# A change to a kernel

A Trainium2 kernel in raw Bass. Each change is traced through the code before it is run; then its result is given, and at the end why.

## The inputs

From the reference program:

~~~python
kernel_name = 'mk_adaln_d1_jaxref_r4_5ee368'
~~~

The reference program's inputs, by name, type and shape:

~~~text
L0_attn_x: float32 [4, 512, 512]
L0_attn_wq: float32 [512, 3072]
L0_attn_wkv_a: float32 [512, 192]
L0_attn_wkv_b: float32 [128, 4096]
L0_attn_wo: float32 [2048, 512]
L0_ffn_wa: float32 [512, 16]
L0_ffn_rg: float32 [16, 512, 256]
L0_ffn_rgb: float32 [16, 256]
L0_ffn_rw1: float32 [16, 512, 256]
L0_ffn_rb1: float32 [16, 256]
L0_ffn_rw2: float32 [16, 256, 512]
L0_ffn_rb2: float32 [16, 512]
L0_ffn_sg: float32 [2, 512, 256]
L0_ffn_sgb: float32 [2, 256]
L0_ffn_sw1: float32 [2, 512, 256]
L0_ffn_sb1: float32 [2, 256]
L0_ffn_sw2: float32 [2, 256, 512]
L0_ffn_sb2: float32 [2, 512]
L0_c: float32 [4, 512]
L0_wmod: float32 [512, 3072]
~~~

## The kernel

This version passes the check below. Parts that the changes do not touch are left out, as marked.

~~~python
from contextlib import ExitStack
import numpy as np
import concourse.bass as bass
from concourse import mybir
ALU = mybir.AluOpType
ACT = mybir.ActivationFunctionType
AX = mybir.AxisListType
F32 = mybir.dt.float32
F32R = mybir.dt.float32r
BF16 = mybir.dt.bfloat16
I32 = mybir.dt.int32
U32 = mybir.dt.uint32
B, S, D = 4, 512, 512
H, NOPE, ROPE, VD, LORA = 16, 128, 64, 128, 128
E, SH, F = 16, 2, 256
P = 128
DC = D // P
FC = F // P
TB = S // P
NT = B * TB
# ... lines 21 to 25 left out
TOP = 2
PB = P
# ... lines 28 to 31 left out
    def __init__(self, eng, sem, base=0):
        self.eng, self.sem, self.base, self.n = eng, sem, base, 0
    def after(self, ins):
        ins.then_inc(self.sem, 1)
        self.wait()
# ... lines 37 to 39 left out
class Kernel:
# ... lines 41 to 45 left out
        self.mod_d = d("mod_d", [B, VECS * D], F32)
# ... lines 47 to 61 left out
    def sb(self, name, shape, dt, ctx=None):
        return (ctx or self.ctx).enter_context(self.nc.sbuf_tensor(name, shape, dt))
    def ps(self, name, shape, dt, ctx):
        return ctx.enter_context(self.nc.psum_tensor(name, shape, dt))
    def sem(self, name):
        self.sems.append(self.nc.alloc_semaphore(name=name))
        return self.sems[-1]
# ... lines 69 to 82 left out
        sb = lambda n, s, d: K.sb(n, s, d, ctx)
# ... lines 84 to 94 left out
        ch = Chain(dve, self.dch, b * (2 * TB))
# ... lines 96 to 128 left out
        self.K = K
# ... lines 130 to 153 left out
        sb = lambda n, s, d: K.sb(n, s, d, ctx)
# ... lines 155 to 166 left out
def stage_front(K, N, X, A, W, modcol):
    nc = K.nc
    NQ = H * ROPE
    NC = LORA + ROPE
# ... lines 171 to 180 left out
    with ExitStack() as ctx:
        sb = lambda n, s, d: K.sb(n, s, d, ctx)
# ... lines 183 to 206 left out
        pr = pc[0:B, 1]
# ... lines 208 to 352 left out
        def scalar(act):
            def h_high(b, c):
                v = b % 2
                act.wait_ge(x_t, b * DC + c + 1)
                if c == 0:
                    act.wait_ge(mc_ok, b + 1)
                act.wait_ge(out_h[v], b // 2 * 16 + 16)
                nc.scalar.activation(hT[v][:, c, 0], px[:, c % 2], ACT.Identity, bias=mc[:, v, 0, c:c + 1],
                                     scale=mc[:, v, 1, c:c + 1]).then_inc(h_hi, 1)
# ... lines 362 to 365 left out
            def take(h):
                act.wait_ge(tr, h + 1)
                nc.scalar.activation(W.wqT[:, :], pw, ACT.Copy).then_inc(ev, 1)
                nc.scalar.activation(W.kvT[:, :], pm[:, 0:KVD], ACT.Copy).then_inc(ev, 1)
            def high(h):
# ... lines 371 to 398 left out
            for e in range(2):
                part = wcst[:, :, LORA + e:NC:2]
# ... lines 401 to 439 left out
        def vector(dve):
# ... lines 441 to 455 left out
            def low(h):
# ... lines 457 to 516 left out
            for e in range(2):
                part = wcst[:, :, LORA + e:NC:2]
# ... lines 519 to 563 left out
        def tensor(pe):
            def x_trans(b, c):
                if b or c >= 2:
                    pe.wait_ge(h_full, b * DC + c - 1)
                for t in range(TB):
                    m = nc.tensor.transpose(px[:, c % 2, t * P:(t + 1) * P], xs[b % 2][:, t, c * P:(c + 1) * P], K.ident[:, :])
                m.then_inc(x_t, 1)
# ... lines 571 to 672 left out
class SecondNorm:
    def __init__(self, K, ctx):
        self.K = K
        sb = lambda n, s, d: K.sb(n, s, d, ctx)
# ... lines 677 to 703 left out
        K = self.K
# ... lines 705 to 708 left out
        K, nc, tt = self.K, self.K.nc, self.K.nc.gpsimd.tensor_tensor
        ch = self.chain
# ... lines 711 to 765 left out
    def last_modulated(self, dve, h, v, op, n, done=None):
        for i in range(TB):
            dve.wait_ge(self.dch, n * TB + i + 1)
            ins = self.K.nc.vector.tensor_tensor(h[:, i], h[:, i], self.rows[:, v], op).then_inc(self.dch, 1)
        if done is not None:
            dve.wait_ge(self.dch, (n + 2) * TB)
            dve.sem_inc(done, 1)
# ... lines 773 to 789 left out
def stage_attention(K, N, X, A, front, rotated, mask_z):
# ... lines 791 to 797 left out
    with ExitStack() as ctx:
        sb = lambda n, s, d: K.sb(n, s, d, ctx)
# ... lines 800 to 803 left out
        pr = [prs[:, i * (i + 1) // 2 * P:(i + 1) * (i + 2) // 2 * P] for i in range(TB)]
# ... lines 805 to 874 left out
        with nc.Block() as block:
            @block.sync
            def _(sp):
# ... lines 878 to 945 left out
            def _(pool):
# ... lines 947 to 992 left out
            def _(act):
# ... lines 994 to 998 left out
                def shares(g):
                    act.wait_ge(rc, g + 1)
                    for i in range(TB):
                        nc.scalar.activation(pr[i], pr[i], ACT.Copy, scale=rinv[:, i:i + 1]).then_inc(nr, 1)
# ... lines 1003 to 1044 left out
            def _(dve):
# ... lines 1046 to 1114 left out
            def _(pe):
# ... lines 1116 to 1189 left out
def stage_ffn(K, N, w1):
    nc = K.nc
    NU = SH * FC
    LAST = B - 1
    RS = 3
    XS = 4
    NA = 8
# ... lines 1197 to 1202 stand in the diff
        w2 = sb("s_w2", [P, SH, FC, 2, D], F32R)
        ring1 = sb("s_ring1", [P, B, DC, 2, S], F32R)
        ring2 = sb("s_ring2", [P, RS, FC, 2, D], F32R)
        hT = ring1
        yT = ring2[:, 1:RS].rearrange("p r f s n -> p (r f) s n")
# ... lines 1208 to 1211 left out
        with ExitStack() as own:
            lt = sb("s_lt", [2 * E, S], F32, own)
        oh = sb("s_oh", [P, XS, P], F32R)
        with ExitStack() as own:
            hx = sb("s_hx", [P, 2, TB, D], F32, own)
# ... lines 1217 to 1223 stand in the diff
        waf = sb("s_waf", [P, DC, E], F32)
        wa = sb("s_wa", [P, DC, P], F32R)
        two = sb("s_two", [2 * E, E], F32)
        wt = sb("s_wt", [P, TOP, NT], F32)
        pos = sb("s_pos", [P, TOP, NT], I32)
# ... lines 1229 to 1232 left out
        tri, ones = sb("s_tri", [P, P], BF16), sb("s_ones", [P, P], BF16)
        mb = sb("s_mb", [P, NT, E], BF16)
        m1, m2, mt = sb("s_m1", [P, NT], F32), sb("s_m2", [P, NT], F32), sb("s_mt", [P, NT], F32)
# ... lines 1236 to 1239 left out
        h3 = N.h
# ... lines 1241 to 1245 left out
        af, oh1, oh2, t1 = (wide(n) for n in range(4))
# ... lines 1247 to 1250 left out
        by_tile = lambda a: a.rearrange("p (k t) -> p k t", t=NT)
        rk, low, high = (by_tile(flat_of(n)) for n in range(3))
        rki = by_tile(flat_of(3)).bitcast(I32)
        own = flat_of(4)
        ids = flat_of(5)[:, 0:NT]
        hots = free[:, NT * E:3 * NT * E].rearrange("p (n e) -> p n e", e=E)
        prod = free[:, 3 * NT * E:5 * NT * E].rearrange("p (n e) -> p n e", e=E)
        spots = hx[:, :, :, :].rearrange("p s t n -> p (s t n)").bitcast(F32R).rearrange("p (m n) -> p m n", n=P)
        takes = ring2[:, 0].rearrange("p f s n -> p (f s n)")[:, 0:TOP * NT * NK].rearrange("p (m n) -> p m n", n=NK)
# ... lines 1260 to 1262 left out
        rev = small[:, 0:E]
        before = small[:, E:E + E * E].rearrange("p (e f) -> p e f", f=E)
        blk, blk1 = (small[:, E + E * E:E + E * E + n] for n in (NBLK, NK))
        line = small[:, NS - P:NS]
# ... lines 1267 to 1275 stand in the diff
        pl = K.ps("s_pl", [P, S], F32, ctx)
        pr, pn = pl[:, NT * E:2 * NT * E], pl[:, 0:E]
        py = pl[:, 0:FC * PB]
        pgf = pg[:, :, :, :].rearrange("p a b n -> p (a b) n")
        final = {LAST: [po[:, 0], po[:, 1], px[:, :], pl[:, :]], 2: [pg[:, 0, 0], pg[:, 0, 1], pg[:, 1, 0], pg[:, 1, 1]]}
        sem = lambda n: K.sem("s_" + n)
# ... lines 1282 to 1284 left out
        h3_ok, acc_free, base3 = sem("h3_ok"), sem("acc_free"), sem("base3")
        bias_t, bias_ok, wa_hi, wa_ok = sem("bias_t"), sem("bias_ok"), sem("wa_hi"), sem("wa_ok")
        x_t, h_hi, h_lo = sem("x_t"), sem("h_hi"), sem("h_lo")
        lg, lt_ok, lg_t, wa_zero = sem("lg"), sem("lt_ok"), sem("lg_t"), sem("wa_zero")
        gate, up, ge, y_ok, y_hi, y_lo = sem("gate"), sem("up"), sem("ge"), sem("y_ok"), sem("y_hi"), sem("y_lo")
        sh_o, so_ok, base_ok = sem("sh_o"), sem("so_ok"), sem("base_ok")
        dch, sig, mb_ok, ranks, zero = sem("dch"), sem("sig"), sem("mb_ok"), sem("ranks"), sem("zero")
        rk_ok, spots_ok, takes_ok, taken, token_ok = sem("rk_ok"), sem("spots_ok"), sem("takes_ok"), sem("taken"), sem("token_ok")
        tab_ok, h3_out, last_ok = sem("tab_ok"), sem("h3_out"), sem("last_ok")
# ... lines 1294 to 1300 stand in the diff
        r_in, s_in, g4_in = many("r_in", NT), {0: sem("s_in0"), 2: sem("s_in2")}, sem("g4_in")
        late_out, late_in = sem("late_out"), sem("late_in")
# ... lines 1303 to 1306 left out
        def blocks(eng, step):
# ... lines 1308 to 1312 left out
            for j in (JL - 1, JL):
                for u in range(XS):
                    if j * XS + u < NBLK:
                        step(j, u)
        def left(j, u, n):
# ... lines 1318 to 1324 stand in the diff
                def rows(b, s):
                    sp.dma_start(hx[:, s], K.h2_d[b * S:(b + 1) * S].rearrange("(t p) n -> p t n", p=P)).then_inc(hx_in[s], 16)
                def weights(dst1, dst2, e, s1, s2):
                    if dst1 is not None:
# ... lines 1329 to 1335 left out
                def gbs(b):
                    sp.dma_start(gbr[:, :], K.mod_d[b:b + 1, 5 * D:6 * D].broadcast_to([P, D])).then_inc(gb_in, 16)
# ... lines 1338 to 1387 left out
                sp.wait_ge(so_ok, 2 * TB)
# ... lines 1389 to 1401 left out
                with sp.Fori(1, E // RS) as i:
                    for s in range(RS):
# ... lines 1404 to 1416 stand in the diff
                    sp.wait_ge(y_out[v], 16 * ((NBLK - v + 1) // 2))
                sp.wait_ge(r_in[turns[AHEAD - 1]], 32)
# ... lines 1419 to 1422 left out
                for i in range(NA):
                    sp.wait_ge(o_out[i], 16 * (NT // NA))
            @block.gpsimd
            def _(pool):
# ... lines 1427 to 1442 stand in the diff
                                            ).then_inc(x_in[k % XS], 16)
                def store(k):
                    pool.wait_ge(yo_ok, k + 1)
                    pool.dma_start(K.y_d[k * PB:(k + 1) * PB, :], yo[:, k % 2]).then_inc(y_out[k % 2], 16)
# ... lines 1447 to 1450 left out
                pool.wait_ge(bs_ok, 1)
# ... lines 1452 to 1472 left out
            def _(act):
                def h_high(b, c):
                    act.wait_ge(x_t, turn(c, b) + 1)
                    nc.scalar.activation(hT[:, b, c, 0], spot(c, b), ACT.Copy).then_inc(h_hi, 1)
# ... lines 1477 to 1480 left out
                def gelu(b, m):
                    n = place_of[b] * NU + m
                    act.wait_ge(gate, n + 1)
                    if m >= 2 or place_of[b] == B - 1:
                        act.wait_ge(y_lo, n - 1)
                    elif b:
                        act.wait_ge(base_ok, place_of[b] * TB - 1 + m)
                    nc.scalar.activation(ys[:, m % 2], pg[:, m % 2, 0], ACT.Gelu, bias=bT[:, m % FC, m // FC:m // FC + 1]).then_inc(ge, 1)
# ... lines 1489 to 1498 stand in the diff
                act.wait_ge(wa_zero, 1)
                nc.scalar.activation(wa[:, :, 0:E], waf[:, :, :], ACT.Copy).then_inc(wa_hi, 1)
                act.wait_ge(bias_ok, 1)
                for m in range(2):
                    gelu(0, m)
                    h_high(1 + m, 0)
                    h_high(1 + m, 1)
                    y_high(0, m)
                    h_high(1 + m, 2)
# ... lines 1508 to 1526 stand in the diff
                    nc.scalar.activation(oh[:, u], sel[:, bass.ds(k, 1)].broadcast_to([P, P]), ACT.Copy).then_inc(oh_ok, 1)
# ... lines 1528 to 1534 stand in the diff
                                     ACT.Copy).then_inc(bs_hi, 1)
                act.wait_ge(tab_ok, 1)
# ... lines 1537 to 1539 left out
                def step(j, u):
# ... lines 1541 to 1550 left out
                    nc.scalar.activation(y2[:, u % 2], pg[:, u % 2, 0, 0:F], ACT.Gelu).then_inc(eg, 1)
                    act.wait_ge(et, k + 1)
                    if not past(j, u, 1):
                        act.wait_ge(bs_ok, 1)
                    nc.scalar.activation(eT[:, u % 2, 0], py.rearrange("p (f n) -> p f n", f=FC), ACT.Copy).then_inc(e_hi, 1)
                blocks(act, step)
                def scaled(i):
                    t = turns[i]
                    act.wait_ge(r_in[t], 32)
                    if i >= NA:
                        act.wait_ge(o_out[i % NA], 16)
                    nc.scalar.activation(at[:, i % NA], got[i % NG][:, i % (NG // 2) * TOP], ACT.Copy, scale=wt[:, 0, t:t + 1]).then_inc(a_ok, 1)
                act.wait_ge(oo, NBLK)
                for m in range(NU):
                    gelu(LAST, m)
# ... lines 1566 to 1583 stand in the diff
                    dve.wait_ge(h_hi, turn(c, b) + 1)
                    tt_(hT[:, b, c, 1], spot(c, b), hT[:, b, c, 0].bitcast(F32), ALU.subtract).then_inc(h_lo, 1)
                def times(b, m):
                    n = place_of[b] * NU + m
                    dve.wait_ge(up, n + 1)
                    dve.wait_ge(ge, n + 1)
                    v.scalar_tensor_tensor(out=ys[:, m % 2], in0=pg[:, m % 2, 1], scalar=bT[:, m % FC, SH + m // FC:SH + m // FC + 1],
                                           in1=ys[:, m % 2], op0=ALU.add, op1=ALU.mult).then_inc(y_ok, 1)
                def y_low(b, m):
                    dve.wait_ge(y_hi, place_of[b] * NU + m + 1)
                    tt_(yT[:, m, 1], ys[:, m % 2], yT[:, m, 0].bitcast(F32), ALU.subtract).then_inc(y_lo, 1)
                def update(b, t):
# ... lines 1596 to 1599 left out
                    dve.wait_ge(sh_o, n + 1)
                    tt_(ys[:, t % 2], po[:, t % 2], gbr[:, :], ALU.mult).then_inc(so_ok, 1)
                    dve.wait_ge(so_ok, n + 1)
                    tt_(bt[:, t], bt[:, t], ys[:, t % 2], ALU.add).then_inc(base_ok, 1)
                def constants_():
# ... lines 1605 to 1635 stand in the diff
                    ch.after(v.tensor_scalar(cnti[:, 1], cnti[:, 0], PB.bit_length() - 1, None, ALU.logical_shift_right))
                    ch.after(v.tensor_copy(nb[:, :], cnti[:, 1]))
                    ch.after(tt_(tt, before, nb[:, :].unsqueeze(1).broadcast_to([P, E, E]), ALU.mult))
                    ch.after(v.tensor_reduce(first[:, :], tt, AX.X, ALU.add))
                def blocks_of():
                    ch.after(tt_(prod, hots, first[:, :].unsqueeze(1).broadcast_to([P, TOP * NT, E]), ALU.mult))
                    ch.after(v.tensor_reduce(own, prod, AX.X, ALU.add))
                    ch.after(tt_(own, own, flat_of(2), ALU.add))
                    for k in range(TOP):
# ... lines 1645 to 1671 stand in the diff
                    ch.after(v.tensor_scalar(be1[:, :], bef[:, 0], 1.0, None, ALU.add))
                    ch.after(v.scalar_tensor_tensor(out=slot[:, :], in0=bef[:, 1], scalar=-float(RS), in1=bef[:, 0],
                                                    op0=ALU.mult, op1=ALU.add))
                    ch.after(v.tensor_scalar(row[:, 1:2], row[:, 0:1], -32.0, None, ALU.add))
# ... lines 1676 to 1682 stand in the diff
                    h_low(0, c)
                dve.wait_ge(wa_hi, 1)
                tt_(wa[:, :, E:2 * E], waf[:, :, :], wa[:, :, 0:E].bitcast(F32), ALU.subtract).then_inc(wa_ok, 1)
# ... lines 1686 to 1689 left out
                v.tensor_copy(bT[:, :, :], po[:, 0, 0:FC * 2 * SH].rearrange("p (f a) -> p f a", f=FC)).then_inc(bias_ok, 1)
# ... lines 1691 to 1702 left out
                h_low(2, 0)
                h_low(2, 1)
                times(0, 1)
                y_low(0, 1)
# ... lines 1707 to 1747 stand in the diff
                        ALU.subtract).then_inc(x_lo, 1)
                def rows(k, j, u):
                    dve.wait_ge(oo, k + 1)
                    if not isinstance(j, int) or j > 0:
# ... lines 1752 to 1758 stand in the diff
                    update(1, t)
                    if t == 2:
                        x_low(0, 0)
                def step(j, u):
# ... lines 1763 to 1766 left out
                    tt_(y2[:, u % 2], pg[:, u % 2, 0, F:2 * F], y2[:, u % 2], ALU.mult).then_inc(em, 1)
                    if past(j, u, 1):
                        rows(k - 1, (j * 2 + (u - 1) // 2) * 16, u + 1)
# ... lines 1770 to 1776 stand in the diff
                        N.last_base(ch, h3, gbr, u)
                        if u == TB - 1:
                            dve.sem_inc(base3, 1)
                blocks(dve, step)
                rows(NBLK - 1, (NBLK - 1) // 2 * 16, NBLK - 1)
                done = [0]
                def combine(its, shared=False):
                    n = done[0]
                    for i in its:
                        t = turns[i]
                        dve.wait_ge(a_ok, i + 1)
                        v.scalar_tensor_tensor(out=at[:, i % NA], in0=got[i % NG][:, i % (NG // 2) * TOP + 1], scalar=wt[:, 1, t:t + 1],
                                               in1=at[:, i % NA], op0=ALU.mult, op1=ALU.add).then_inc(cch, 1)
                    for k, i in enumerate(its):
                        dve.wait_ge(cch, n + k + 1)
                        tt_(at[:, i % NA], at[:, i % NA], gb4[:, turns[i] // TB], ALU.mult).then_inc(cch, 1)
# ... lines 1793 to 1799 left out
                def finish(its):
                    n = done[0]
                    for i in its:
                        b, t = turns[i] // TB, turns[i] % TB
                        dve.wait_ge(sh_o, place_of[b] * TB + t + 1)
                        dve.wait_ge(cch, n)
                        tt_(total[b][:, t], final[b][t], gb4[:, b], ALU.mult).then_inc(cch, 1)
                    for k, i in enumerate(its):
                        b, t = turns[i] // TB, turns[i] % TB
                        dve.wait_ge(cch, n + k + 1)
                        tt_(at[:, i % NA], at[:, i % NA], total[b][:, t], ALU.add).then_inc(o_ok, 1)
                    done[0] = n + len(its)
                dve.wait_ge(g4_in, 16 * B)
                dve.wait_ge(base3, 1)
                for m in range(NU):
# ... lines 1815 to 1834 stand in the diff
            def _(pe):
                def x_trans(b, c):
                    n = turn(c, b)
                    if n >= 6:
                        pe.wait_ge(h_lo, n if b == LAST and c else n - 1)
                    src = N.h if b in (0, LAST) else hx[:, b % 2]
                    for t in range(TB):
                        m = nc.tensor.transpose(spot(c, b)[:, t * P:(t + 1) * P], src[:, t, c * P:(c + 1) * P], K.ident[:, :])
                    m.then_inc(x_t, 1)
                def router(b):
                    pe.wait_ge(h_lo, turn(DC - 1, b) + 1)
                    if b:
                        pe.wait_ge(lt_ok, b)
                    dst = px[:, :] if b == LAST else po[:, 0]
                    for c in range(DC):
                        for s_ in range(2):
                            m = nc.tensor.matmul(dst, wa[:, c], hT[:, b, c, s_], start=c + s_ == 0, stop=c + s_ == DC)
                    m.then_inc(lg, 1)
                def by_token(b):
                    pe.wait_ge(lt_ok, b + 1)
                    for t in range(TB):
# ... lines 1856 to 1862 stand in the diff
                    if a == 0 and n >= 2:
                        pe.wait_ge(y_ok, n - 1)
                    if b == 0:
                        pe.wait_ge(sw1_in[e], 16)
                    o = slice(a * F + f * P, a * F + (f + 1) * P)
                    for c in range(DC):
                        if b == 0 and m == 0 and a == 0:
                            pe.wait_ge(h_lo, c + 1)
# ... lines 1871 to 1876 stand in the diff
                    q = slice(t * P, (t + 1) * P)
                    split3(nc, po[:, t % 2], [(yT[:, m, 0, q], yT[:, m, 1, q], w2[:, m // FC, m % FC, 0], w2[:, m // FC, m % FC, 1])
                                              for m in range(NU)]).then_inc(sh_o, 1)
                def part(b, t, ms, dst=None):
                    for m in ms:
                        q = slice(t * P, (t + 1) * P)
                        o, y, w = po[:, t % 2] if dst is None else dst, yT[:, m, :, q], w2[:, m // FC, m % FC]
                        nc.tensor.matmul(o, y[:, 0], w[:, 0], start=m == 0, stop=False)
                        nc.tensor.matmul(o, y[:, 0], w[:, 1], start=False, stop=False)
# ... lines 1886 to 1895 stand in the diff
                        if t == 0 and between is not None:
                            between()
                    pe.wait_ge(y_lo, b * NU + NU)
                    for t in range(2):
                        part(b, t, [NU - 1]).then_inc(sh_o, 1)
                def closing(b):
# ... lines 1902 to 1905 left out
                    for t in range(2):
                        if b == 2:
                            pe.wait_ge(y_ok, n + 3)
                        if t == 0:
                            pe.wait_ge(y_lo, n + NU - 1)
                        part(b, t, range(NU - 1), final[b][t])
                    pe.wait_ge(y_lo, n + NU)
                    for t in range(2):
                        part(b, t, [NU - 1], final[b][t]).then_inc(sh_o, 1)
                    if b == 2:
# ... lines 1916 to 1934 stand in the diff
                pe.wait_ge(K.rows_in, 16)
                for c in range(DC):
                    x_trans(0, c)
                for m in range(2):
# ... lines 1939 to 1950 left out
                    x_trans(1 + m, 3)
                pe.wait_ge(wa_ok, 1)
                pe.wait_ge(bias_ok, 1)
# ... lines 1954 to 1997 stand in the diff
                        pe.wait_ge(x_lo, k)
                    for c in range(DC):
                        m = nc.tensor.transpose(px[:, c * P:(c + 1) * P], xg[:, u % XS, c * P:(c + 1) * P], K.ident[:, :])
# ... lines 2001 to 2021 left out
                def out(k, u, e, s):
# ... lines 2023 to 2029 left out
                    nc.tensor.matmul(po[:, u % 2], oh[:, u], bs[:, 1], start=False, stop=True).then_inc(oo, 1)
                def step(k, e, s, old):
# ... lines 2032 to 2037 left out
                    if k == 1:
                        pe.wait_ge(so_ok, 2 * TB)
                    if k:
                        out(k - 1, (k - 1) % XS, *old)
                    pe.wait_ge(em, k + 1)
                    for f in range(FC):
# ... lines 2044 to 2064 stand in the diff
                        now, old = (expert(0), place(0)), None
                    second(1, t)
# ... lines 2067 to 2069 left out
                pe.wait_ge(bs_ok, 1)
                pe.wait_ge(y_ok, 2 * NU)
# ... lines 2072 to 2085 left out
def program(nc, ins, out):
    with ExitStack() as ctx:
        K = Kernel(nc, ctx, ins, out)
        K_N = ExitStack()
        with K_N:
            N = SecondNorm(K, K_N)
# ... lines 2092 to 2096 left out
            with ExitStack() as att:
                A = Batch(K, att, hT)
                X = Front(K, att)
# ... lines 2100 to 2131 left out
~~~

## The check

Each version is built for the chip and then run in the instruction-level simulator with its race detector on. The run must end, and the outputs must be finite and agree with the reference within bounds. A version can fail by a data race, a semaphore race, a deadlock, NaN or inf, wrong values, a read of memory that it has not written, or a refusal by the build. The simulator fills memory that was never written with NaN and refuses most reads of bytes that still belong to an earlier tile.

## Change 1, to the kernel above

~~~diff
--- before.py
+++ after.py
@@ -1197,6 +1197,7 @@
     NG = 8
     NS = E + E * E + NBLK + P
     NK = NBLK + 1
+    NP = 18
     JL = NBLK // XS
     with ExitStack() as ctx:
         sb = lambda n, s, d, c=ctx: K.sb(n, s, d, c)
@@ -1217,7 +1218,7 @@
         with ExitStack() as own:
             xT = sb("s_xT", [P, 2, 2, DC, PB], F32R, own)
             eT = sb("s_eT", [P, 2, 2, FC, PB], F32R, own)
-            bs = sb("s_bs", [P, 2, 2 * F], F32R, own)
+        bs = hx[:, 1, 2:TB].bitcast(F32R)
         at = sb("s_at", [P, NA, D], F32)
         bst = lt[0:2 * SH, 0:F]
         bT = sb("s_bT", [P, FC, 2 * SH], F32)
@@ -1267,9 +1268,8 @@
         gb4 = N.h
         total = [N.rows, N.acc, N.t, N.x]
         turns = [*range(TB, 2 * TB), *range(TB), *range(LAST * TB, NT), *range(2 * TB, LAST * TB)]
-        AHEAD = 3
+        AHEAD = 2
         place_of = {0: 0, 1: 1, LAST: 2, 2: 3}
-        early, end_ = slice(0, LAST * TB), slice(LAST * TB, NT)
         pg = K.ps("s_pg", [P, 2, 2, S], F32, ctx)
         po = K.ps("s_po", [P, 2, D], F32, ctx)
         px = K.ps("s_px", [P, S], F32, ctx)
@@ -1294,7 +1294,7 @@
         pre1_in, pre2_in, rw1_in, rw2_in = many("pre1_in", RS), many("pre2_in", RS), many("rw1_in", RS), many("rw2_in", RS)
         landed1, landed2 = sem("landed1"), sem("landed2")
         x_in, tr, x_hi, x_lo = many("x_in", XS), sem("tr"), sem("x_hi"), sem("x_lo")
-        bs_zero, bs_hi, bs_ok, oh_ok = sem("bs_zero"), sem("bs_hi"), sem("bs_ok"), sem("oh_ok")
+        bs_hi, bs_ok, oh_ok = sem("bs_hi"), sem("bs_ok"), sem("oh_ok")
         fo, eg, em, et, e_hi, e_lo = sem("fo"), sem("eg"), sem("em"), sem("et"), sem("e_hi"), sem("e_lo")
         step_e, step_p = sem("step_e"), sem("step_p")
         oo, yo_ok, y_out = sem("oo"), sem("yo_ok"), many("y_out", 2)
@@ -1318,7 +1318,7 @@
             return not isinstance(j, int) or j * XS + u + n < NBLK
         def past(j, u, n):
             return not isinstance(j, int) or j * XS + u >= n
-        tiles_m = {LAST: [[], [0], [1, 2], [3, 4]], 2: [[14], [15], [], []]}
+        tiles_m = {LAST: [[], [], [0], [1, 2]], 2: [[11], [12], [13], [14]]}
         with nc.Block() as block:
             @block.sync
             def _(sp):
@@ -1404,13 +1404,13 @@
                         expert(i * RS + s, i, s)
                 for e in range(E // RS * RS, E):
                     expert(e, e // RS, e % RS)
-                sp.wait_ge(base3, 1)
-                for b in range(B):
-                    sp.dma_start(gb4[:, b], K.mod_d[b:b + 1, 5 * D:6 * D].broadcast_to([P, D])).then_inc(g4_in, 16)
                 sp.wait_ge(oo, sp.value_load(lead[0:1, E - 2:E - 1], min_val=1, max_val=NBLK))
                 sp.sem_inc(step_p, 1)
                 sp.dma_start(late.rearrange("p c s n -> p (c s n)").bitcast(F32),
                              K.h2T_d.rearrange("p c s n -> p (c s n)")).then_inc(late_in, 16)
+                sp.wait_ge(base3, 1)
+                for b in range(B):
+                    sp.dma_start(gb4[:, b], K.mod_d[b:b + 1, 5 * D:6 * D].broadcast_to([P, D])).then_inc(g4_in, 16)
                 sp.wait_ge(tr, NBLK)
                 sp.dma_start(total[0][:, :, :], K.sum_d[0].rearrange("t p n -> p t n")).then_inc(s_in[0], 16)
                 for v in range(2):
@@ -1427,16 +1427,11 @@
                 N.chain = Chain(pool, N.pch)
                 nc.gpsimd.memset(ones[:, :], 1.0).then_inc(zero, 1)
                 N.last_rstd(pool)
-                def spots_of(b):
-                    for k in range(TOP):
-                        for n in range(b * TB, b * TB + TB):
-                            m = nc.gpsimd.tensor_scalar(spots[:, k * NT + n], line, low[:, k, n:n + 1], ids[:, n:n + 1],
-                                                        ALU.is_equal, ALU.mult)
-                    m.then_inc(spots_ok, 1)
                 pool.wait_ge(rk_ok, 1)
                 pool.wait_ge(x_t, LAST * DC)
-                for b in range(LAST):
-                    spots_of(b)
+                for n in range(NP):
+                    nc.gpsimd.tensor_scalar(spots[:, n], line, low[:, n // NT, n % NT:n % NT + 1], ids[:, n % NT:n % NT + 1],
+                                            ALU.is_equal, ALU.mult).then_inc(spots_ok, 1)
                 def load_x(k):
                     pool.indirect_dma_start(out=xg[:, k % XS], out_offset=None, in_=K.h2_d,
                                             in_offset=bass.IndirectOffsetOnAxis(ap=token[:, k:k + 1], axis=0)
@@ -1489,10 +1484,9 @@
                 def y_high(b, m):
                     act.wait_ge(y_ok, place_of[b] * NU + m + 1)
                     nc.scalar.activation(yT[:, m, 0], ys[:, m % 2], ACT.Copy).then_inc(y_hi, 1)
-                def affinity(g, part):
-                    act.wait_ge(lg_t, (LAST, B)[g])
-                    nc.scalar.activation(af[:, part], pl[:, part.start * E:part.stop * E].rearrange("p (t e) -> p t e", e=E),
-                                         ACT.Sigmoid).then_inc(sig, 1)
+                def affinity():
+                    act.wait_ge(lg_t, B)
+                    nc.scalar.activation(af, pl[:, 0:NT * E].rearrange("p (t e) -> p t e", e=E), ACT.Sigmoid).then_inc(sig, 1)
                 for c in range(DC):
                     h_high(0, c)
                 act.wait_ge(wa_in, 48)
@@ -1508,19 +1502,18 @@
                     h_high(1 + m, 3)
                 gelu(0, 2)
                 logits(0)
+                h_high(LAST, 0)
                 y_high(0, 2)
                 logits(1)
+                h_high(LAST, 1)
                 gelu(0, 3)
                 logits(2)
+                h_high(LAST, 2)
+                h_high(LAST, 3)
                 y_high(0, 3)
-                affinity(0, early)
-                for c in range(DC):
-                    h_high(LAST, c)
-                gelu(1, 0)
                 logits(LAST)
-                y_high(1, 0)
-                affinity(1, end_)
-                for m in range(1, NU):
+                affinity()
+                for m in range(NU):
                     gelu(1, m)
                     y_high(1, m)
                 def one_hot(k, u):
@@ -1528,7 +1521,7 @@
                 def x_high(k, u):
                     act.wait_ge(tr, k + 1)
                     nc.scalar.activation(xT[:, u % 2, 0], px[:, :].rearrange("p (c n) -> p c n", c=DC), ACT.Copy).then_inc(x_hi, 1)
-                act.wait_ge(bs_zero, 1)
+                act.wait_ge(taken, 1)
                 act.wait_ge(br_in, 96)
                 nc.scalar.activation(bs[0:E], braw[0:E], ACT.Copy)
                 nc.scalar.activation(eT[32:32 + E].rearrange("p u s f n -> p (u s f n)"), braw[32:32 + E].rearrange("p a n -> p (a n)"),
@@ -1566,18 +1559,18 @@
                     y_high(LAST, m)
                     for i in tiles_m[LAST][m]:
                         scaled(i)
-                for i in range(5, 14):
+                for i in range(3, 11):
                     scaled(i)
                 for m in range(NU):
                     gelu(2, m)
                     y_high(2, m)
                     for i in tiles_m[2][m]:
                         scaled(i)
+                scaled(15)
             @block.vector
             def _(dve):
-                wide_of = lambda part: part.stop - part.start
-                over = lambda a, part: a[:, part].unsqueeze(2).broadcast_to([P, wide_of(part), E])
-                under = lambda a, part: a.unsqueeze(1).broadcast_to([P, wide_of(part), E])
+                over = lambda a: a.unsqueeze(2).broadcast_to([P, NT, E])
+                under = lambda a: a.unsqueeze(1).broadcast_to([P, NT, E])
                 tt_, v = nc.vector.tensor_tensor, nc.vector
                 ch = Chain(dve, dch)
                 def h_low(b, c):
@@ -1605,31 +1598,29 @@
                     dve.wait_ge(c_in, 48)
                     ch.after(v.tensor_copy(tri[:, :], trif))
                     ch.after(v.tensor_scalar(ids, blk[:, 0:NT], float(P), row[:, 0:1], ALU.mult, ALU.add))
-                def best(m, hot, g, part):
+                def best(m, hot):
                     if hot is oh1:
-                        dve.wait_ge(sig, g + 1)
-                    ch.after(v.tensor_reduce(m[:, part], af[:, part], AX.X, ALU.max))
-                    ch.after(tt_(t1[:, part], af[:, part], over(m, part), ALU.is_equal))
-                    ch.after(tt_(t1[:, part], t1[:, part], under(rev, part), ALU.mult))
-                    ch.after(v.tensor_reduce(mt[:, part], t1[:, part], AX.X, ALU.max))
-                    ch.after(tt_(hot[:, part], t1[:, part], over(mt, part), ALU.is_equal))
+                        dve.wait_ge(sig, 1)
+                    ch.after(v.tensor_reduce(m[:, :], af, AX.X, ALU.max))
+                    ch.after(tt_(t1, af, over(m[:, :]), ALU.is_equal))
+                    ch.after(tt_(t1, t1, under(rev), ALU.mult))
+                    ch.after(v.tensor_reduce(mt[:, :], t1, AX.X, ALU.max))
+                    ch.after(tt_(hot, t1, over(mt[:, :]), ALU.is_equal))
                     if hot is oh1:
-                        flat = lambda a: a[:, part].rearrange("p t e -> p (t e)")
+                        flat = lambda a: a.rearrange("p t e -> p (t e)")
                         ch.after(v.scalar_tensor_tensor(out=flat(af), in0=flat(hot), scalar=-2.0, in1=flat(af),
                                                         op0=ALU.mult, op1=ALU.add))
                     else:
-                        tt_(mb[:, part], oh1[:, part], oh2[:, part], ALU.add).then_inc(mb_ok, 1)
-                def ranked(g, part):
-                    dve.wait_ge(ranks, 2 * g + 1)
+                        tt_(mb[:, :], oh1, oh2, ALU.add).then_inc(mb_ok, 1)
+                def ranked():
+                    dve.wait_ge(ranks, 2)
                     for k, hot in enumerate((oh1, oh2)):
-                        ch.after(tt_(t1[:, part], pr[:, part.start * E:part.stop * E].rearrange("p (t e) -> p t e", e=E),
-                                     hot[:, part], ALU.mult))
-                        ch.after(v.tensor_reduce(rk[:, k, part], t1[:, part], AX.X, ALU.add))
-                    ch.after(v.tensor_copy(rki[:, :, part], rk[:, :, part]))
-                    ch.after(v.tensor_scalar(rki[:, :, part], rki[:, :, part], PB.bit_length() - 1, None, ALU.logical_shift_right))
-                    ch.after(v.tensor_copy(high[:, :, part], rki[:, :, part]))
-                    ch.after(v.scalar_tensor_tensor(out=low[:, :, part], in0=high[:, :, part], scalar=-float(PB),
-                                                    in1=rk[:, :, part], op0=ALU.mult, op1=ALU.add))
+                        ch.after(tt_(t1, pr.rearrange("p (t e) -> p t e", e=E), hot, ALU.mult))
+                        ch.after(v.tensor_reduce(rk[:, k], t1, AX.X, ALU.add))
+                    ch.after(v.tensor_copy(rki, rk))
+                    ch.after(v.tensor_scalar(rki, rki, PB.bit_length() - 1, None, ALU.logical_shift_right))
+                    ch.after(v.tensor_copy(high, rki))
+                    ch.after(v.scalar_tensor_tensor(out=low, in0=high, scalar=-float(PB), in1=rk, op0=ALU.mult, op1=ALU.add))
                     dve.sem_inc(rk_ok, 1)
                 def counts():
                     ch.after(v.tensor_scalar(cnti[:, 0], pn, 1.0, float(PB - 1), ALU.max, ALU.add))
@@ -1645,27 +1636,18 @@
                         half = slice(k * NT, (k + 1) * NT)
                         tt_(takes[:, half], own[:, half].unsqueeze(2).broadcast_to([P, NT, NK]),
                             blk1.unsqueeze(1).broadcast_to([P, NT, NK]), ALU.is_equal).then_inc(takes_ok, 1)
-                def last_spots():
-                    for k in range(TOP):
-                        for n in range(LAST * TB, NT):
-                            m = v.tensor_scalar(spots[:, k * NT + n], line, low[:, k, n:n + 1], ids[:, n:n + 1],
-                                                ALU.is_equal, ALU.mult)
-                    m.then_inc(last_ok, 1)
+                def last_spots(ns):
+                    for n in ns:
+                        v.tensor_scalar(spots[:, n], line, low[:, n // NT, n % NT:n % NT + 1], ids[:, n % NT:n % NT + 1],
+                                        ALU.is_equal, ALU.mult).then_inc(last_ok, 1)
                 def tokens():
                     dve.wait_ge(taken, 1)
                     v.tensor_copy(token[:, :], pl[:, 0:NK]).then_inc(token_ok, 1)
-                def shares():
-                    ch.after(v.scalar_tensor_tensor(out=pos[:, :, :], in0=by_tile(own), scalar=float(PB), in1=low,
-                                                    op0=ALU.mult, op1=ALU.add))
-                    ch.after(tt_(mt[:, :], m1[:, :], m2[:, :], ALU.add))
-                    ch.after(v.reciprocal(mt[:, :], mt[:, :]))
-                    ch.after(tt_(wt[:, 0], m1[:, :], mt[:, :], ALU.mult))
-                    ch.after(tt_(wt[:, 1], m2[:, :], mt[:, :], ALU.mult))
+                def tables():
                     ch.after(v.tensor_copy(lead[:, :], first[:, :]))
                     ch.after(tt_(first[:, :], first[:, :], nb[:, :], ALU.add))
                     ch.after(tt_(cmp, first[:, :].unsqueeze(1).broadcast_to([P, NBLK, E]),
                                  blk.unsqueeze(2).broadcast_to([P, NBLK, E]), ALU.is_le))
-                def tables():
                     ch.after(v.tensor_reduce(bef[:, 0], cmp, AX.X, ALU.add))
                     ch.after(v.tensor_reduce(bef[:, 1], cmp[:, :, RS - 1::RS], AX.X, ALU.add))
                     ch.after(v.tensor_scalar(bef[:, 0], bef[:, 0], float(E - 1), None, ALU.min))
@@ -1676,7 +1658,14 @@
                     ch.after(v.memset(sel[64:P], 0.0))
                     ch.after(v.tensor_scalar(sel[0:32], bef[0:32, 0], row[0:32, 0:1], None, ALU.is_equal))
                     ch.after(v.tensor_scalar(sel[32:64], bef[32:64, 0], row[32:64, 1:2], None, ALU.is_equal))
+                    ch.after(v.scalar_tensor_tensor(out=pos[:, :, :], in0=by_tile(own), scalar=float(PB), in1=low,
+                                                    op0=ALU.mult, op1=ALU.add))
                     dve.sem_inc(tab_ok, 1)
+                def shares():
+                    ch.after(tt_(mt[:, :], m1[:, :], m2[:, :], ALU.add))
+                    ch.after(v.reciprocal(mt[:, :], mt[:, :]))
+                    ch.after(tt_(wt[:, 0], m1[:, :], mt[:, :], ALU.mult))
+                    ch.after(tt_(wt[:, 1], m2[:, :], mt[:, :], ALU.mult))
                 v.memset(wa[:, :, 2 * E:P].bitcast(U32), 0).then_inc(wa_zero, 1)
                 tt_(two[:, :], K.ident[0:2 * E, 0:E], K.ident[0:2 * E, E:2 * E], ALU.add)
                 for c in range(DC):
@@ -1707,41 +1696,37 @@
                 h_low(2, 2)
                 h_low(2, 3)
                 N.last_modulated(dve, h3, 2, ALU.mult, 3)
+                N.last_modulated(dve, h3, 1, ALU.add, 4, h3_ok)
+                constants_()
                 times(0, 2)
                 y_low(0, 2)
-                N.last_modulated(dve, h3, 1, ALU.add, 4, h3_ok)
-                constants_()
+                h_low(LAST, 0)
+                h_low(LAST, 1)
+                h_low(LAST, 2)
                 times(0, 3)
+                h_low(LAST, 3)
                 y_low(0, 3)
-                best(m1, oh1, 0, early)
-                best(m2, oh2, 0, early)
-                h_low(LAST, 0)
                 update(0, 0)
                 update(0, 1)
-                h_low(LAST, 1)
+                best(m1, oh1)
+                best(m2, oh2)
                 update(0, 2)
-                h_low(LAST, 2)
                 update(0, 3)
-                h_low(LAST, 3)
-                ranked(0, early)
                 times(1, 0)
                 y_low(1, 0)
-                best(m1, oh1, 1, end_)
-                best(m2, oh2, 1, end_)
+                ranked()
+                counts()
+                blocks_of()
                 times(1, 1)
                 y_low(1, 1)
-                ranked(1, end_)
-                counts()
-                blocks_of()
-                last_spots()
+                last_spots(range(NP, 25))
+                tables()
                 times(1, 2)
                 y_low(1, 2)
-                shares()
-                tables()
+                last_spots(range(25, TOP * NT))
                 times(1, 3)
                 y_low(1, 3)
                 tokens()
-                v.memset(bs[:, :, :].bitcast(U32), 0).then_inc(bs_zero, 1)
                 def x_low(k, u):
                     dve.wait_ge(x_hi, k + 1)
                     tt_(xT[:, u % 2, 1], px[:, :].rearrange("p (c n) -> p c n", c=DC), xT[:, u % 2, 0].bitcast(F32),
@@ -1752,7 +1737,7 @@
                         dve.wait_ge(y_out[u % 2], j)
                     v.tensor_copy(yo[:, u % 2], po[:, u % 2]).then_inc(yo_ok, 1)
                 for t in range(TB):
-                    if t == 0:
+                    if t == 1:
                         dve.wait_ge(bs_hi, 1)
                         tt_(bs[32:32 + E].rearrange("p a n -> p (a n)"), braw[32:32 + E].rearrange("p a n -> p (a n)"),
                             eT[32:32 + E].rearrange("p u s f n -> p (u s f n)").bitcast(F32), ALU.subtract).then_inc(bs_ok, 1)
@@ -1770,7 +1755,9 @@
                     dve.wait_ge(e_hi, k + 1)
                     tt_(eT[:, u % 2, 1], py.rearrange("p (f n) -> p f n", f=FC), eT[:, u % 2, 0].bitcast(F32),
                         ALU.subtract).then_inc(e_lo, 1)
-                    if not past(j, u, XS):
+                    if isinstance(j, int) and j == 0 and u == 1:
+                        shares()
+                    if isinstance(j, int) and j == JL - 1:
                         if u == 0:
                             dve.wait_ge(gb_in, 16 * 3)
                             dve.wait_ge(h3_out, 16)
@@ -1815,20 +1802,21 @@
                     times(LAST, m)
                     y_low(LAST, m)
                     combine(tiles_m[LAST][m])
-                for i in (5, 6, 7):
+                for i in range(3, TB + TB):
                     combine([i])
                 combine([8], True)
+                finish([8])
                 combine([9], True)
-                finish([8, 9])
+                finish([9])
                 combine([10], True)
                 finish([10])
-                combine([11], True)
-                finish([11])
-                combine([12, 13], True)
                 for m in range(NU):
                     times(2, m)
                     y_low(2, m)
                     combine(tiles_m[2][m], True)
+                    if m == 0:
+                        finish([11])
+                combine([15], True)
                 for i in range(12, 16):
                     finish([i])
             @block.tensor
@@ -1856,7 +1844,7 @@
                         o = (b * TB + t) * E
                         m = nc.tensor.matmul(pl[:, o:o + E], lt[:, t * P:(t + 1) * P], two[:, :], start=True, stop=True)
                     m.then_inc(lg_t, 1)
-                def first_(b, m, a, done):
+                def first_(b, m, a, done, between=None):
                     n = place_of[b] * NU + m
                     e, f = m // FC, m % FC
                     h = late if b == 2 else hT[:, b]
@@ -1871,6 +1859,8 @@
                         nc.tensor.matmul(pg[:, m % 2, a], w1[:, e, c, 0, o], h[:, c, 0], start=c == 0, stop=False)
                         nc.tensor.matmul(pg[:, m % 2, a], w1[:, e, c, 0, o], h[:, c, 1], start=False, stop=False)
                         r = nc.tensor.matmul(pg[:, m % 2, a], w1[:, e, c, 1, o], h[:, c, 0], start=False, stop=c == DC - 1)
+                        if between is not None:
+                            between(c)
                     r.then_inc(done, 1)
                 def second(b, t):
                     pe.wait_ge(so_ok, b * TB + t - 1)
@@ -1886,10 +1876,12 @@
                         last = nc.tensor.matmul(o, y[:, 1], w[:, 0], start=False, stop=m == NU - 1)
                     return last
                 def first_two(b, between=None):
+                    pe.wait_ge(y_lo, b * NU + NU - 1)
                     for t in range(2):
-                        if t == 0:
+                        if b:
+                            pe.wait_ge(so_ok, b * TB + t - 1)
+                        else:
                             pe.wait_ge(lt_ok, LAST)
-                            pe.wait_ge(y_lo, b * NU + NU - 1)
                             for e in range(SH):
                                 pe.wait_ge(sw2_in[e], 16)
                         part(b, t, range(NU - 1))
@@ -1916,19 +1908,15 @@
                         pe.wait_ge(y_ok, n + NU)
                     for t in range(2, TB):
                         part(b, t, range(NU), final[b][t]).then_inc(sh_o, 1)
-                def order(g, part_):
-                    if g == 0:
-                        pe.wait_ge(zero, 1)
-                    pe.wait_ge(mb_ok, g + 1)
-                    t0, t1_ = part_.start, part_.stop
-                    cols = lambda t: pr[:, t * E:t1_ * E].rearrange("p (t e) -> p t e", e=E)
-                    nc.tensor.matmul(pr[:, t0 * E:t1_ * E], tri[:, :], mb[:, part_].rearrange("p t e -> p (t e)"), start=True, stop=False)
-                    for t in range(t1_ - 1):
-                        to = max(t + 1, t0)
-                        r = nc.tensor.matmul(cols(to), ones[:, :], mb[:, t:t + 1].broadcast_to([P, t1_ - to, E]),
-                                             start=False, stop=t == t1_ - 2)
+                def order():
+                    pe.wait_ge(zero, 1)
+                    pe.wait_ge(mb_ok, 1)
+                    cols = lambda t: pr[:, t * E:NT * E].rearrange("p (t e) -> p t e", e=E)
+                    nc.tensor.matmul(pr, tri[:, :], mb[:, :].rearrange("p t e -> p (t e)"), start=True, stop=False)
+                    for t in range(NT - 1):
+                        r = nc.tensor.matmul(cols(t + 1), ones[:, :], mb[:, t:t + 1].broadcast_to([P, NT - t - 1, E]),
+                                             start=False, stop=t == NT - 2)
                     r.then_inc(ranks, 1)
-                def tally():
                     for t in range(NT):
                         r = nc.tensor.matmul(pn, ones[:, :], mb[:, t], start=t == 0, stop=t == NT - 1)
                     r.then_inc(ranks, 1)
@@ -1954,44 +1942,43 @@
                 first_(0, 2, 0, gate)
                 router(0)
                 first_(0, 2, 1, up)
+                pe.wait_ge(h3_ok, 1)
+                x_trans(LAST, 0)
                 by_token(0)
                 router(1)
+                x_trans(LAST, 1)
                 first_(0, 3, 0, gate)
                 by_token(1)
                 router(2)
+                x_trans(LAST, 2)
                 first_(0, 3, 1, up)
+                x_trans(LAST, 3)
                 first_two(0, lambda: by_token(2))
-                pe.wait_ge(h3_ok, 1)
-                x_trans(LAST, 0)
-                order(0, early)
+                router(LAST)
                 second(0, 2)
-                x_trans(LAST, 1)
+                by_token(LAST)
                 second(0, 3)
-                x_trans(LAST, 2)
                 first_(1, 0, 0, gate)
-                x_trans(LAST, 3)
+                order()
                 first_(1, 0, 1, up)
-                router(LAST)
-                pe.wait_ge(rk_ok, 1)
-                first_(1, 1, 0, gate)
-                by_token(LAST)
-                first_(1, 1, 1, up)
-                order(1, end_)
-                tally()
-                for m in range(2, NU):
+                for m in range(1, NU - 1):
                     first_(1, m, 0, gate)
                     first_(1, m, 1, up)
-                def take(o):
-                    k = o // NT
-                    if o % NT == 0:
-                        pe.wait_ge(takes_ok, k + 1)
-                    if o == 0:
-                        pe.wait_ge(spots_ok, LAST)
-                    if o == LAST * TB:
-                        pe.wait_ge(last_ok, 1)
-                    for n in (o, o + 1):
-                        m = nc.tensor.matmul(pl[:, 0:NK], spots[:, n], takes[:, n], start=n == 0, stop=n == TOP * NT - 1)
-                    return m
+                taking = [0, None]
+                def take(n):
+                    for _ in range(n):
+                        o = taking[0]
+                        if o % NT == 0:
+                            pe.wait_ge(takes_ok, o // NT + 1)
+                        if o < NP:
+                            pe.wait_ge(spots_ok, o + 1)
+                        else:
+                            pe.wait_ge(last_ok, o - NP + 1)
+                        taking[1] = nc.tensor.matmul(pl[:, 0:NK], spots[:, o], takes[:, o], start=o == 0, stop=o == TOP * NT - 1)
+                        taking[0] += 1
+                first_(1, NU - 1, 0, gate, lambda c: take(4))
+                first_(1, NU - 1, 1, up, lambda c: take(4))
+                taking[1].then_inc(taken, 1)
                 def trans(k, j, u):
                     pe.wait_ge(x_in[u % XS], j * 16 + 16)
                     if past(j, u % XS, 1):
@@ -2044,21 +2031,7 @@
                         m = nc.tensor.transpose(py[:, f * PB:(f + 1) * PB], y2[:, u % 2, f * P:(f + 1) * P], K.ident[:, :])
                     m.then_inc(et, 1)
                     return ahead
-                pe.wait_ge(so_ok, TB)
-                pe.wait_ge(y_lo, NU + NU - 1)
-                o = 0
-                for t in range(2):
-                    for m in range(NU - 1):
-                        q, y, w = slice(t * P, (t + 1) * P), yT[:, m], w2[:, m // FC, m % FC]
-                        for a, i in ((0, 0), (0, 1), (1, 0)):
-                            nc.tensor.matmul(po[:, t], y[:, a, q], w[:, i], start=m + a + i == 0, stop=False)
-                            if o < TOP * NT:
-                                taking = take(o)
-                                o += 2
-                taking.then_inc(taken, 1)
-                pe.wait_ge(y_lo, 2 * NU)
-                for t in range(2):
-                    part(1, t, [NU - 1]).then_inc(sh_o, 1)
+                first_two(1)
                 for t in (2, 3):
                     if t == 3:
                         pe.sem_inc(step_e, 1)
~~~

### Trace

1. Diff inventory.
 - Constants: NP=18 is added and AHEAD goes from 3 to 2.
 - `bs` becomes `hx[:, 1, 2:TB]`. `bs_zero` and its memset go.
 - `tiles_m` changes.
 - SP: the `gb4` loads move after the `late` load.
 - Pool writes spots 0..17, one `spots_ok` each. DVE writes 18..31, one `last_ok` each.
 - ACT: one `affinity`; `h_high(LAST, c)` is earlier; the bs copy waits `taken`; the places of the `scaled` calls change.
 - DVE: `best`/`ranked` run once over all tiles; `tables` comes before `last_spots(25..)`; `pos` is after `sel`; `shares` moves to step (0,1); the bias low part moves to t==1; `last_base` moves to j==JL-1; combine/finish are regrouped.
 - PE: LAST transposes are earlier; `order` runs once (pl bank); takes are interleaved into `first_(1, 3, ...)`; `first_two(1)` replaces the hand loop.

2. Does the new `bs` land on other bytes? `hx` is 2·4·512·4 = 16384 B and is released before `xT` (8192 B) and `eT` (4096 B) are placed, so the old `bs` (4096 B) began at offset 12288. `hx[:, 1, 2:TB]` is offset 8192+4096 = 12288, length 4096. The bytes are the same. `at` is 8·512·4 = 16384 B and spans the same range, so the footprint does not change. Shape [P,2,512] equals [P,2,2F], and the F32R bitcast is the form `spots` already uses.

3. Without the memset, what do unwritten bs rows hold? bs covers spots 24..31, all written by `last_spots` (25..31, and 24 in range(18,25)) on 128 partitions. The values are 0 or a token id, so finite. The one-hot rows: `sel[64:P]` is 0; rows 16..31 compare bef ≤ 15 with row ≥ 16, giving 0; rows 48..63 compare with row−32 ≥ 16, giving 0. Zero times finite contributes nothing.

4. May ACT overwrite those spots? `act.wait_ge(taken, 1)` precedes the bs and eT writes. `taken` is on the last take matmul: 4 takes × 4 values of c × 2 calls = 32, so the last is o=31, with stop. The skill's TensorE page says matmuls complete in program order, so all spots reads are over. The old path went through DVE, which waited `taken` as well.

5. Spot producers. Take o<18 waits `spots_ok` o+1; o=18 waits `last_ok` 1; o=31 waits 14. DVE supplies 7 (18..24), then 7 (25..31). Each semaphore has one incrementing engine. Pool's `x_t` ≥ 12 covers the hx transposes of batches 1 and 2, which PE issues before any LAST one.

6. Can PE block in the takes while DVE needs PE? DVE's `last_spots(25..)` follows `times(1, 2)`, needing `up` 7 and `ge` 7. PE issued `first_(1, 2, 1)` earlier, and ACT's gelu(1,2) needs `y_lo` ≥ 5, from y_low(1,0). `times(1, 3)` comes after last_spots. `first_(1,3,0)` itself needs `y_ok` ≥ 6, from times(1,1). No cycle.

7. LAST transposes, traced.
 - PE waits `h3_ok`; DVE reaches it before `times(0, 2)`, with no need of later PE work. x_trans(LAST,0) gives x_t 13.
 - ACT: gelu(0,2), logits(0), h_high(LAST,0), y_high(0,2). DVE: times(0,2), y_low(0,2), h_low(LAST,0) gives h_lo 13.
 - x_trans(LAST,1) waits 13; by_token(1) needs lt_ok 2, from logits(1), before h_high(LAST,1).
 - x_trans(LAST,2) waits 14 and (LAST,3) waits 15; DVE has done LAST 0..2 before `times(0, 3)`. `up` 4 precedes x_trans(LAST,3). ACT does h_high(LAST,3), then y_high(0,3), matching DVE's times(0,3), h_low(LAST,3), y_low(0,3). It advances.
 - The `spot` definition is left out; its waits inside x_trans are unchanged.

8. router(LAST) waits h_lo 16 and writes px. second(0,2) needs so_ok 1; DVE's update(0,0) is before `best`, which needs `sig` through by_token(LAST). by_token(LAST) needs lt_ok 4, and ACT runs logits(LAST) before affinity. Closed without a cycle.

9. pl bank. ACT reads logits after lg_t 4. `order` writes pr and pn after `mb_ok`, which follows `sig`. Is there a collision between the pn sum and DVE reading pr? `dve.wait_ge(ranks, 2)` waits for both groups. The pn start clears written-bits in the bank, but pr has finished accumulating. The removed `pe.wait_ge(rk_ok, 1)` guarded by_token(LAST) against a half-done ranking; by_token(LAST) now precedes `order`. The next pl write is take 0, behind `takes_ok`, after ranked, counts and blocks_of on DVE. Clean.

10. Moved `pos`: could `cmp` have destroyed `own`? The cmp placement is left out. `low` and `ids` were read by Pool in the passing code with nothing ordering them before cmp, so cmp avoids flat_of(1) and flat_of(5). `own` is flat_of(4), in the same family and seemingly between them. The printed lines show no overlap. `wt` is now written in step (0,1); ACT reads it after `oo` ≥ NBLK, through PE waits on later DVE work.

11. first_two(1): po[:,0] waits so_ok 3 and po[:,1] waits 4, the last readers from updates (0,2) and (0,3). y_lo 7, then 8, are reached before `tokens`. Update(1,0) needs sh_o 5 from here, and bs_ok follows at t==1. PE and ACT wait on bs_ok only later, and nothing in first_two or second(1, 2) needs it.

12. `last_base` at JL−1: JL−1 is a plain integer after the hardware loop, so u=0..3 run once, and the `ch` count stays static since shares and last_base are outside the loop. SP's base3 wait now follows `late`; DVE needs neither `gb4` nor `late` to reach base3, and the N.rows load still comes after base3. Whether other left-out storage sits on N.x cannot be seen.

13. Tail: ACT scales 0; 1,2; 3..10; 11; 12; 13; 14; 15. DVE combines in that order. Finishes run 8, 9, 10, 11, then 12..15, each once. scaled(15) needs o_out[7], from tile 7, combined long before. finish([11]) needs sh_o 12 from LAST's closing, and sits after times(2,0). Gather waits are left out, so reuse of `got` rests on unseen counts.

14. Nothing printed breaks. The riskiest new access is PE reading bs rows never zeroed; it is closed by `last_spots(range(25, TOP * NT))` and the first range, with finite values against zero one-hots, and by `act.wait_ge(taken, 1)`. Residual doubt lies in hidden aliases of cmp, N.x and the gathers. The forecast is a pass.

Verdict before the run: it passes the check (chance of passing: 82 in 100).

### Result

The version passed the check.

## Why change 1 passed

A near version read memory that it had not written, or went out of bounds:

~~~text
RuntimeError: Attempt to read data for sbuf tensor s_bs (id: 68) accessed memory that's potentially conflicting with
  - s_hx (line 63, 
~~~

From that version to this one:

~~~diff
--- before.py
+++ after.py
@@ -1219,5 +1219,5 @@
             xT = sb("s_xT", [P, 2, 2, DC, PB], F32R, own)
             eT = sb("s_eT", [P, 2, 2, FC, PB], F32R, own)
-            bs = sb("s_bs", [P, 2, 2 * F], F32R, own)
+        bs = hx[:, 1, 2:TB].bitcast(F32R)
         at = sb("s_at", [P, NA, D], F32)
         bst = lt[0:2 * SH, 0:F]
~~~

The delicate place is `bs`. The change removes `v.memset(bs[:, :, :].bitcast(U32), 0)`, yet the printed `bs` writes cover only `bs[0:E]` and `bs[32:32 + E]`. The block matmul `nc.tensor.matmul(po[:, u % 2], oh[:, u], bs[:, 1], ...)` reads all 128 partitions.

The line that keeps this right is `bs = hx[:, 1, 2:TB].bitcast(F32R)`. It makes the table part of `s_hx` itself, at byte 12288 with length 4096, which is spots 24 to 31. `last_spots(range(NP, 25))` and `last_spots(range(25, TOP * NT))` write these on every partition. The other rows therefore hold 0 or a token id, and their `sel` rows are zero, so they add nothing. `act.wait_ge(taken, 1)` keeps the new rows from overwriting spots that the take matmuls still read.

The near version differs only in `bs = sb("s_bs", [P, 2, 2 * F], F32R, own)`. The bytes are likely the same, but they now belong to a new tensor whose other rows nothing writes under that name. The message says so: a read of `s_bs` conflicts with `s_hx`. The rule that bytes of an earlier tensor may not be read comes from the check and the message. The message does not name the instruction; it is likely the `bs` matmul.

The trace in hindsight. The forecast was right. Step 3 decided it: bs is spots 24 to 31, all written, and the unused rows meet zero weights. Step 4 closed the overwrite with `taken`. Step 2 noted equal bytes but did not say that owning them through `hx` is what matters; the near version shows equal addresses are not enough. Step 10 on `cmp` was a guess from left-out placement, step 7 relied on the left-out `turn` and `spot`, and step 13 left the gather waits open. The pass settles these for the simulator's run: no overlap of `cmp` with `own` and no gather race was reported. On a chip they are not run.

To carry over. When a change drops a zero fill because old finite data can stand in the unused rows, check that the table is a view of the tensor that wrote those bytes, that every partition was written, and that the weights for those rows are zero.
